# Selective state-space layer: convolution, layer norm, clipped scan, gate, residual output

A Trainium2 kernel in raw Bass, and a series of changes to it. Each change is traced through the code, then its result is given.

The kernel cuts a sequence of 1024 positions into NCH = 32 chunks of 32 steps and pipelines them over k = -2 to 32, the middle ones in a hardware loop unrolled by two. The tensor engine transposes x, runs the input and parameter projections through two alternating PSUM banks and the output projection through `b_ps`, and broadcasts each step's x into four `xb` banks. The scalar engine empties the other PSUM banks, applies Silu, Square, Tanh and Sqrt, and writes `xn`, `d_xn` and the gates. The vector engine runs the clipped recurrence step by step from `w` into the ring `g`, while gpsimd does most convolution sums, normalisation, C weights, gating and the residual add. All order between engines comes from hand-written semaphores: each job on the shared banks counts once on `a_full` and `a_free`, and each DMA adds 16 to the semaphore of its group.

## The inputs

The reference program's inputs, by name, type and shape:

~~~text
x: float32 [4, 1024, 512]
cond_2048: float32 [4, 1024]
L0_cond_W_in: float32 [2048, 512]
L0_cond_W_conv: float32 [1024, 1, 4]
L0_cond_b_conv: float32 [1024]
L0_cond_ln_g: float32 [1024]
L0_cond_ln_b: float32 [1024]
L0_cond_W_xproj: float32 [48, 1024]
L0_cond_W_dt: float32 [16, 16]
L0_cond_b_dt: float32 [16]
L0_cond_A_log: float32 [16]
L0_cond_D: float32 [1024]
L0_cond_W_out: float32 [512, 1024]
~~~

## The kernel

This version passes the check below.

~~~python
from contextlib import ExitStack
import concourse.bass as bass
from concourse import mybir
F32 = mybir.dt.float32
BF16 = mybir.dt.bfloat16
ALU = mybir.AluOpType
ACT = mybir.ActivationFunctionType
P = 128
B, S, DM, DI, NS = 4, 1024, 512, 1024, 16
TAPS = 4
T = 32
NCH = S // T
TOK = B * T
NT = DI // P
KC = DM // P
HALF = DI // 2
GRP = 16
NG = T // GRP
SLOTS = T // 4
RING = 16
XB = 4
SPLIT = 3
XROWS = 2 * SPLIT
XK = XROWS * 4 * B
FIRST, SECOND, LATE = 4, 8, 2
PRM_DMAS = 2 * B
EPS = 1e-5
LIM = 10.0
HIST = TAPS - 1
DMA = 16
XW = 3
V_AT = (3, 4, 6)
PR_AT = (24, 26, 27, 28, 29, 31)
STATS, XT, XR0, PROJ, TOK0, TOK1, XR1, GATE0, GATE1 = range(9)
V_BCONV, V_G, V_B, V_D, V_TEMB, V_ALL = TAPS, TAPS + 1, TAPS + 2, TAPS + 3, TAPS + 4, TAPS + 4 + B
def job(k, place):
    if isinstance(k, int):
        if k == -2:
            return (XT, XR0, XR1).index(place)
        if k == NCH - 2:
            return 9 * k + 12 + (STATS, PROJ, TOK0, TOK1, GATE0, GATE1).index(place)
    return k * 9 + (12 + place)
def job_bank(k, par, place):
    return job(k, place) % 2 if isinstance(k, int) else (par + place) % 2
def build(nc, x, vec, w_in, w_out, w_bc, w_dtx, w_dt, nvec, sel, ident, perm, mask, out):
    with ExitStack() as ctx:
        def sb(name, shape, dt=F32):
            return ctx.enter_context(nc.sbuf_tensor(name, shape, dt))
        def ps(name):
            return ctx.enter_context(nc.psum_tensor(name, [P, 512], F32))
        def sem(name):
            return ctx.enter_context(nc.semaphore(name))
        w_in_s = sb("w_in_s", [P, KC, 2 * DI])
        w_out_s = sb("w_out_s", [P, NT, DM])
        w_proj = sb("w_proj", [P, NT, 32, 3])
        w_dtx_s = sb("w_dtx_s", [NS, NT, P])
        w_dt_s = sb("w_dt_s", [NS, 32])
        vec_s = sb("vec_s", [P, NT, V_ALL])
        nvec_s = sb("nvec_s", [P, 2])
        neg_a = sb("neg_a", [P, 2])
        sel_s = sb("sel_s", [XK, 4, P], BF16)
        ident_s = sb("ident_s", [P, P])
        perm_s = sb("perm_s", [P, P])
        mask_s = sb("mask_s", [P, 8])
        mean_w = sb("mean_w", [P, 32])
        pick_w = sb("pick_w", [P, P])
        ones_w = sb("ones_w", [P, 32])
        zeros = sb("zeros", [P, T])
        conv_bias = sb("conv_bias", [P, NT, B])
        neg_w = sb("neg_w", [P, NT, TAPS])
        w_sum = sb("w_sum", [P, NT, 2])
        x_in = sb("x_in", [P, DM])
        x_t = sb("x_t", [P, 2, KC, TOK])
        taps = [sb(f"taps{q}", [P, 4, TAPS, B, HIST + T]) for q in range(2)]
        cv = [sb(f"cv{q}", [P, 512]) for q in range(2)]
        cv2 = sb("cv2", [P, 512])
        xn = sb("xn", [P, NT, TOK])
        sq = sb("sq", [P, NT, TOK])
        st = sb("st", [P, 3, TOK])
        st_part = sb("st_part", [P, 2 * TOK])
        rs = sb("rs", [P, 2, TOK])
        d_xn = [sb(f"d_xn{i}", [P, NT, TOK]) for i in range(2)]
        gate = [sb(f"gate{i}", [P, NT, TOK]) for i in range(2)]
        pr = sb("pr", [P, TOK])
        x_tok = [sb(f"x_tok{h}", [P, 512]) for h in range(2)]
        rem = sb("rem", [P, 512])
        parts = [sb(f"parts{h}", [P, SPLIT, 512], BF16) for h in range(2)]
        xs = [sb(f"xs{i}", [XK, T // 4, 512], BF16) for i in range(2)]
        prm = sb("prm", [P, 4, T])
        tmp = sb("tmp", [P, 4, T])
        prod = sb("prod", [P, 2, T])
        inv = sb("inv", [P, T])
        cp = sb("cp", [P, T])
        par = [sb(f"par{i}", [P, 3, T]) for i in range(2)]
        cw = [sb(f"cw{g}", [P, 4 * (4 * 32 + 8)]) for g in range(NG)]
        w = sb("w", [P, 512])
        g = sb("g", [P, RING, 512])
        y_row = [sb(f"y_row{i}", [P, 512]) for i in range(2)]
        y_sum = [sb(f"y_sum{i}", [P, 32, GRP]) for i in range(2)]
        yg = [sb(f"yg{i}", [P, NT * B, T]) for i in range(2)]
        x_res = sb("x_res", [P, DM])
        o_sb = [sb(f"o_sb{i}", [P, DM]) for i in range(2)]
        xb = [ps(f"xb{i}") for i in range(XB)]
        y_ps = ps("y_ps")
        a_ps = [ps(f"a_ps{i}") for i in range(2)]
        b_ps = ps("b_ps")
        ident_loaded, first_loaded, second_loaded, late_loaded = sem("ident_loaded"), sem("first_loaded"), sem("second_loaded"), sem("late_loaded")
        x_loaded, res_loaded, prm_loaded, xs_loaded, stored = (
            sem(n) for n in ("x_loaded", "res_loaded", "prm_loaded", "xs_loaded", "stored"))
        a_full, a_free, b_full = (sem(n) for n in ("a_full", "a_free", "b_full"))
        xt_ready, silu_done, sq_done = (sem(n) for n in ("xt_ready", "silu_done", "sq_done"))
        taps_free, conv_step, conv_done = ([sem(f"{n}{q}") for q in range(2)] for n in ("taps_free", "conv_step", "conv_done"))
        var_step, ln_step, ln_done, xn_ready, sq_n_done, dxn_ready, gate_ready = (
            sem(n) for n in ("var_step", "ln_step", "ln_done", "xn_ready", "sq_n_done", "dxn_ready", "gate_ready"))
        pr_ready, tok_ready, hi_ready, rem_ready, mid_ready, lo_ready = (
            sem(n) for n in ("pr_ready", "tok_ready", "hi_ready", "rem_ready", "mid_ready", "lo_ready"))
        th_ready, a_ready, prod_ready, inv_ready, par_ready, cp_ready, cw_ready = (
            sem(n) for n in ("th_ready", "a_ready", "prod_ready", "inv_ready", "par_ready", "cp_ready", "cw_ready"))
        x_bc, x_used, clipped, y_batch, y_rows, y_turned, y_summed, gated, out_rows, out_ready = (
            sem(n) for n in ("x_bc", "x_used", "clipped", "y_batch", "y_rows", "y_turned", "y_summed", "gated", "out_rows", "out_ready"))
        consts_set, w_dt_made, w_dt_ready, bias_step, bias_ready, cw_zero, a_made = (
            sem(n) for n in ("consts_set", "w_dt_made", "w_dt_ready", "bias_step", "bias_ready", "cw_zero", "a_made"))
        partial_full, partial_ready = sem("partial_full"), sem("partial_ready")
        bn_ready, u_ready, var_ready, std_ready, rstd_ready = (sem(n) for n in ("bn_ready", "u_ready", "var_ready", "std_ready", "rstd_ready"))
        def chan(jh):
            return (jh % 2) * HALF + (jh // 2) * P
        def chunks(eng, one):
            first = 3
            for k in range(-2, first):
                one(k, k % 2)
            turns = (NCH - 3 - first) // 2
            with eng.Fori(0, turns) as i:
                one(i * 2 + first, first % 2)
                one(i * 2 + (first + 1), (first + 1) % 2)
            for k in range(first + 2 * turns, NCH + 1):
                one(k, k % 2)
        def at(k, which):
            return isinstance(k, int) and k == which
        def has(k, lo, hi):
            return lo <= k <= hi if isinstance(k, int) else True
        def conv(eng, two, c, quad):
            eng.wait_ge(a_free, job(c - 2, (XR0, XR1)[quad]) + 1)
            if has(c, 1, NCH):
                eng.wait_ge(silu_done, c * 2 + (quad - 1))
            tp, total, step, n = taps[quad], cv[quad], conv_step[quad], c * 4
            by_tap = "p (a b t) -> p a b t"
            eng.tensor_tensor(total[:, :].rearrange(by_tap, a=4, b=B), tp[:, :, 0, :, 0:T], tp[:, :, 1, :, 1:1 + T], ALU.add).then_inc(step, 1)
            eng.tensor_tensor(two[:, :].rearrange(by_tap, a=4, b=B), tp[:, :, 2, :, 2:2 + T], tp[:, :, 3, :, 3:3 + T], ALU.add).then_inc(step, 1)
            eng.wait_ge(step, n + 2)
            eng.tensor_tensor(total[:, :], total[:, :], two[:, :], ALU.add).then_inc(step, 1)
            eng.tensor_copy(tp[:, :, :, :, 0:HIST].rearrange("p a k b t -> p (a k b) t"),
                            tp[:, :, :, :, T:T + HIST].rearrange("p a k b t -> p (a k b) t")).then_inc(taps_free[quad], 1)
            eng.wait_ge(step, n + 3)
            rows = total[:, :].rearrange("p (a t) -> p a t", t=T)
            eng.tensor_tensor(rows, rows, conv_bias[:, 4 * quad:4 * quad + 4, :].rearrange("p a b -> p (a b)").unsqueeze(2)
                              .to_broadcast([P, 16, T]), ALU.add).then_inc(step, 1)
            eng.wait_ge(step, n + 4)
            eng.sem_inc(conv_done[quad], 1)
        block = ctx.enter_context(nc.Block())
        @block.sync
        def _(sp):
            w_rows = w_in.rearrange("(c p) n -> p c n", p=P)
            quad_cols = [[slice(HALF * h + 2 * P * quad, HALF * h + 2 * P * (quad + 1)) for h in range(2)] for quad in range(2)]
            sp.dma_start(x_in[:, :], x[:, 0:T, :]).then_inc(x_loaded, DMA)
            sp.dma_start(ident_s[:, :], ident).then_inc(ident_loaded, DMA)
            for dst, src in ((vec_s[:, :, :], vec), (nvec_s[:, :], nvec)):
                sp.dma_start(dst, src).then_inc(first_loaded, DMA)
            for cols in quad_cols[0]:
                sp.dma_start(w_in_s[:, :, cols], w_rows[:, :, cols]).then_inc(first_loaded, DMA)
            for cols in quad_cols[1]:
                sp.dma_start(w_in_s[:, :, cols], w_rows[:, :, cols]).then_inc(second_loaded, DMA)
            for dst, src in ((w_proj[:, :, :, :], w_bc), (w_dtx_s[:, :, :], w_dtx), (w_dt_s[:, :], w_dt),
                             (sel_s[:, :, :], sel), (perm_s[:, :], perm), (mask_s[:, :], mask)):
                sp.dma_start(dst, src).then_inc(second_loaded, DMA)
            for dst, src in ((w_in_s[:, :, DI:2 * DI], w_rows[:, :, DI:2 * DI]), (w_out_s[:, :, :], w_out)):
                sp.dma_start(dst, src).then_inc(late_loaded, DMA)
            def one(k, kp):
                np_ = (kp + 1) % 2
                def val(v):
                    return v if isinstance(v, int) else sp.snap(v)
                k0, k1, k2, steps = val(k), val(k + 1), val(k + 2), val(k * T)
                lo_h = [val(k * 2 + (3 + h)) for h in range(2)]
                turned = val(job(k, XT) + 1) if has(k, -2, NCH - 3) else None
                at_prev, at_this, at_next = val((k - 1) * T), val(k * T), val((k + 3) * T)
                if has(k, -2, NCH - 4):
                    sp.wait_ge(a_full, turned)
                    sp.dma_start(x_in[:, :], x[:, bass.ds(at_next, T), :]).then_inc(x_loaded, DMA)
                if has(k, -1, NCH - 2):
                    sp.wait_ge(pr_ready, k2)
                    for b in range(B):
                        sp.dma_start(prm[32 * b:32 * b + 32, 0:3, :], pr[0:96, T * b:T * b + T]).then_inc(prm_loaded, DMA)
                        sp.dma_start(prm[32 * b:32 * b + 32, 3, :], pr[96:P, T * b:T * b + T]).then_inc(prm_loaded, DMA)
                    if has(k, 1, NCH):
                        sp.wait_ge(x_bc, steps)
                    for h in range(2):
                        sp.wait_ge(lo_ready, lo_h[h])
                        wide = xs[np_][:, :, :].ap[0][0]
                        for part in range(SPLIT):
                            rows = bass.AP(tensor=xs[np_][:, :, :].tensor, offset=(2 * part + h) * wide,
                                           ap=[[XROWS * wide, 4 * B], [512, T // 4], [1, 512]])
                            sp.dma_start(rows, parts[h][:, part, :]).then_inc(xs_loaded, DMA)
                if has(k, 1, NCH):
                    sp.wait_ge(out_ready, k0)
                    sp.dma_start(out[:, bass.ds(at_prev, T), :], o_sb[np_][:, :]).then_inc(stored, DMA)
                if has(k, 0, NCH - 1):
                    sp.dma_start(x_res[:, :], x[:, bass.ds(at_this, T), :]).then_inc(res_loaded, DMA)
            chunks(sp, one)
            sp.wait_ge(stored, DMA * NCH)
        @block.tensor
        def _(pe):
            def open_job(k, place):
                n = job(k, place)
                if not isinstance(n, int) or n >= 2:
                    pe.wait_ge(a_free, n - 1)
            def in_quad(k, kp, chunk_par, place, quad, col0, s):
                if s == 0:
                    open_job(k, place)
                jh = 4 * quad + s
                for c in range(KC):
                    mm = pe.matmul(a_ps[job_bank(k, kp, place)][:, TOK * s:TOK * s + TOK],
                                   w_in_s[:, c, col0 + chan(jh):col0 + chan(jh) + P],
                                   x_t[:, chunk_par, c, :], start=(c == 0), stop=(c == KC - 1))
                if s == 3:
                    mm.then_inc(a_full, 1)
            def x_transpose(k, kp):
                open_job(k, XT)
                if at(k, -2):
                    pe.wait_ge(ident_loaded, DMA)
                pe.wait_ge(x_loaded, (k + 3) * DMA)
                for c in range(KC):
                    mm = pe.transpose(a_ps[job_bank(k, kp, XT)][:, TOK * c:TOK * c + TOK],
                                      x_in[:, P * c:P * c + P], ident_s[:, :])
                mm.then_inc(a_full, 1)
            def bring_x(k, kp, t):
                q = t // (T // 4)
                if isinstance(k, int) and k == 0 and t < XB:
                    pass
                else:
                    pe.wait_ge(x_used, k * T + (t - XB + 1))
                pe.matmul(xb[t % XB][:, :], sel_s[:, q, :], xs[kp][:, t % (T // 4), :],
                          start=True, stop=True).then_inc(x_bc, 1)
            def contract(k, slot):
                grp, r = slot // 4, slot % 4
                pe.wait_ge(clipped, k * T + 4 * slot + 4)
                if r == 0:
                    if grp == 0:
                        pe.wait_ge(cw_ready, k * 2 + 1)
                    else:
                        pe.wait_ge(cw_ready, k * 2 + 2)
                    if not (isinstance(k, int) and k == 0 and grp == 0):
                        pe.wait_ge(y_rows, k * 2 + grp)
                for c in range(4):
                    t = 4 * slot + c
                    s = 4 * r + c
                    mm = pe.matmul(y_ps[32 * c:32 * c + 32, :], cw[grp][:, 32 * s:32 * s + 32], g[:, t % RING, :],
                                   start=(r == 0), stop=(r == 3), tile_position=(0, 32 * c))
                mm.then_inc(y_batch, 1)
            def y_turn(k, grp):
                pe.wait_ge(y_rows, k * 2 + (grp + 1))
                if grp == 1:
                    pe.wait_ge(y_turned, k * 2 + 1)
                elif not (isinstance(k, int) and k == 0):
                    pe.wait_ge(out_rows, k)
                for j in range(4):
                    mm = pe.transpose(b_ps[:, P * j:P * j + P], y_row[grp][:, P * j:P * j + P], perm_s[:, :])
                mm.then_inc(b_full, 1)
            def out_part(k, kp, quarter):
                if quarter == 0:
                    pe.wait_ge(gated, k * 2 + 2)
                jh = quarter
                mm = pe.matmul(b_ps[:, :], yg[kp][:, B * jh:B * jh + B, :], w_out_s[:, jh, :],
                               start=(jh == 0), stop=(jh == NT - 1))
                if jh == NT - 1:
                    mm.then_inc(b_full, 1)
            def stats_partial(k, kp):
                open_job(k, STATS)
                if at(k, -1):
                    pe.wait_ge(consts_set, 1)
                pe.wait_ge(sq_done, k * 2 + 4)
                for part, src in ((0, xn), (1, sq)):
                    for jh in range(NT):
                        c = jh % 4
                        mm = pe.matmul(a_ps[job_bank(k, kp, STATS)][32 * c:32 * c + 32, TOK * part:TOK * part + TOK],
                                       mean_w[:, :], src[:, jh, :], start=(jh < 4), stop=(jh >= 4), tile_position=(0, 32 * c))
                mm.then_inc(partial_full, 1)
            def stats_total(k, kp):
                pe.wait_ge(partial_ready, k + 2)
                pe.matmul(a_ps[job_bank(k, kp, STATS)][:, 2 * TOK:4 * TOK], pick_w[:, :], st_part[:, :],
                          start=True, stop=True).then_inc(a_full, 1)
            def project(k, kp, part):
                if part == 0:
                    open_job(k, PROJ)
                    pe.wait_ge(sq_n_done, k * 2 + 4)
                    if at(k, -1):
                        pe.wait_ge(w_dt_ready, 1)
                for jh in range(4 * part, 4 * part + 4):
                    for kind in range(4):
                        lhs = w_cols[:, jh, 32 * kind:32 * kind + 32] if kind < 3 else ones_w[:, :]
                        mm = pe.matmul(a_ps[job_bank(k, kp, PROJ)][32 * kind:32 * kind + 32, 0:TOK], lhs,
                                       (xn if kind < 3 else sq)[:, jh, :], start=(jh == 0), stop=(jh == NT - 1),
                                       tile_position=(0, 32 * kind))
                if part == 1:
                    mm.then_inc(a_full, 1)
            w_cols = w_proj[:, :, :, :].rearrange("p a s k -> p a (s k)")
            def to_tokens(k, kp, h):
                place = (TOK0, TOK1)[h]
                open_job(k, place)
                for j in range(4):
                    mm = pe.transpose(a_ps[job_bank(k, kp, place)][:, P * j:P * j + P], xn[:, 2 * j + h, :], ident_s[:, :])
                mm.then_inc(a_full, 1)
            def one(k, kp):
                np_ = (kp + 1) % 2
                scan, front1, front2 = has(k, 0, NCH - 1), has(k, -2, NCH - 3), has(k, -1, NCH - 2)
                back = has(k, 1, NCH)
                for slot in range(SLOTS):
                    for s in range(4):
                        t = 4 * slot + s
                        if scan:
                            if t + XB - 1 < T:
                                bring_x(k, kp, t + XB - 1)
                        if at(k, -1) and t == 6 * 4:
                            pe.wait_ge(xs_loaded, 2 * SPLIT * DMA)
                            for first in range(XB - 1):
                                bring_x(0, 0, first)
                        if t + XB - 1 >= T and has(k, 0, NCH - 2):
                            if t + XB - 1 == T:
                                pe.wait_ge(xs_loaded, (k + 2) * (2 * SPLIT * DMA))
                            bring_x(k + 1, np_, t + XB - 1 - T)
                        if s == 1:
                            if slot == 0 and back:
                                contract(k - 1, SLOTS - 1)
                            if slot > 0 and scan:
                                contract(k, slot - 1)
                        if slot == 0 and s == 0 and front2:
                            stats_partial(k, kp)
                        if slot == 0 and s == 2 and front2:
                            stats_total(k, kp)
                        if slot == 0 and s == 3 and front1:
                            x_transpose(k, kp)
                        if slot == 1 and s == 0 and back:
                            y_turn(k - 1, 1)
                        if slot == 1 and front1:
                            if s == 0:
                                pe.wait_ge(xt_ready, k + 3)
                                if at(k, -2):
                                    pe.wait_ge(first_loaded, FIRST * DMA)
                            in_quad(k, kp, kp, XR0, 0, 0, s)
                        if slot in (2, 5) and back:
                            out_part(k - 1, np_, 4 * (slot == 5) + s)
                        if slot == 3 and s < 2 and front2:
                            project(k, kp, s)
                        if slot == 3 and s >= 2 and front2:
                            to_tokens(k, kp, s - 2)
                        if slot == 4 and s == 0 and at(k, -2):
                            pe.wait_ge(second_loaded, SECOND * DMA)
                        if slot == 5 and s == 0 and at(k, -2):
                            for jh in range(NT):
                                mm = pe.matmul(b_ps[:, 32 * jh:32 * jh + 32], w_dtx_s[:, jh, :], w_dt_s[:, :], start=True, stop=True)
                            mm.then_inc(w_dt_made, 1)
                        if slot == 6 and s == 0 and at(k, -1):
                            pe.wait_ge(late_loaded, LATE * DMA)
                        if slot == 4 and front1:
                            in_quad(k, kp, kp, XR1, 1, 0, s)
                        if slot == 6 and front2:
                            in_quad(k, kp, np_, GATE0, 0, DI, s)
                        if slot == 6 and s == 3 and scan:
                            y_turn(k, 0)
                        if slot == 7 and front2:
                            in_quad(k, kp, np_, GATE1, 1, DI, s)
            chunks(pe, one)
        @block.scalar
        def _(act):
            def take(k, kp, place):
                act.wait_ge(a_full, job(k, place) + 1)
                return a_ps[job_bank(k, kp, place)]
            def start():
                act.wait_ge(first_loaded, FIRST * DMA)
                act.activation(neg_a[:, 0:1], nvec_s[:, 0:1], ACT.Tanh).then_inc(a_made, 1)
                act.wait_ge(a_made, 1)
                act.activation(neg_a[:, 1:2], neg_a[:, 0:1], ACT.Copy, scale=-0.01).then_inc(a_made, 1)
                act.wait_ge(a_made, 2)
            def gates(k, kp, place, quad, chunk_par):
                src = take(k, kp, place)
                if has(k, 1, NCH):
                    act.wait_ge(gated, k * 2)
                act.activation(gate[chunk_par][:, 4 * quad:4 * quad + 4, :].rearrange("p a b -> p (a b)"), src[:, :],
                               ACT.Silu).then_inc(a_free, 1)
            def rows_out(k, grp):
                act.wait_ge(y_batch, k * SLOTS + 4 * (grp + 1))
                if has(k, 1, NCH):
                    act.wait_ge(b_full, k * 3 - (2 if grp == 0 else 1))
                act.activation(y_row[grp][:, :], y_ps[:, :], ACT.Copy).then_inc(y_rows, 1)
            def turned_out(k, grp):
                act.wait_ge(b_full, k * 3 + (grp + 1))
                if has(k, 1, NCH):
                    act.wait_ge(gated, k * 2 + (grp - 1))
                act.activation(y_sum[grp][:, :, :].rearrange("p a t -> p (a t)"), b_ps[:, :], ACT.Copy).then_inc(y_turned, 1)
            def product_out(k, kp):
                act.wait_ge(b_full, k * 3 + 3)
                if has(k, 1, NCH):
                    act.wait_ge(stored, k * DMA)
                act.activation(o_sb[kp][:, :], b_ps[:, :], ACT.Copy).then_inc(out_rows, 1)
            def silu(c, quad):
                act.wait_ge(conv_done[quad], c + 1)
                part = xn[:, 4 * quad:4 * quad + 4, :].rearrange("p a b -> p (a b)")
                act.activation(part, cv[quad][:, :], ACT.Silu).then_inc(silu_done, 1)
                act.wait_ge(silu_done, c * 2 + (quad + 1))
                act.activation(sq[:, 4 * quad:4 * quad + 4, :].rearrange("p a b -> p (a b)"), part,
                               ACT.Square).then_inc(sq_done, 1)
            def times_d(k, np_):
                if has(k, 1, NCH):
                    act.wait_ge(y_summed, k * 2)
                for jh in range(NT):
                    last = act.activation(d_xn[np_][:, jh, :], xn[:, jh, :], ACT.Copy, scale=vec_s[:, jh, V_D:V_D + 1])
                last.then_inc(dxn_ready, 1)
            def tap_products(k, kp, quad):
                src = take(k, kp, (XR0, XR1)[quad])
                act.wait_ge(taps_free[quad], k + 3)
                for d in range(4):
                    for tap in range(TAPS):
                        last = act.activation(taps[quad][:, d, tap, :, HIST:HIST + T],
                                              src[:, TOK * d:TOK * d + TOK].rearrange("p (b t) -> p b t", b=B),
                                              ACT.Copy, scale=vec_s[:, 4 * quad + d, tap:tap + 1])
                last.then_inc(a_free, 1)
            def one(k, kp):
                np_ = (kp + 1) % 2
                scan, front1, front2 = has(k, 0, NCH - 1), has(k, -2, NCH - 3), has(k, -1, NCH - 2)
                back = has(k, 1, NCH)
                if at(k, -1):
                    start()
                if front2:
                    act.wait_ge(partial_full, k + 2)
                    bank = a_ps[job_bank(k, kp, STATS)]
                    act.activation(st_part[:, :], bank[:, 0:2 * TOK], ACT.Copy).then_inc(partial_ready, 1)
                if back:
                    rows_out(k - 1, 1)
                if front2:
                    src = take(k, kp, STATS)
                    act.activation(st[:, 0, :], src[:, 2 * TOK:3 * TOK], ACT.Copy)
                    act.activation(st[:, 1, :], src[:, 2 * TOK:3 * TOK], ACT.Square)
                    act.activation(st[:, 2, :], src[:, 3 * TOK:4 * TOK], ACT.Copy, bias=EPS).then_inc(a_free, 1)
                if front1:
                    src = take(k, kp, XT)
                    act.activation(x_t[:, kp, :, :].rearrange("p a b -> p (a b)"), src[:, :], ACT.Copy).then_inc(xt_ready, 1)
                    act.wait_ge(xt_ready, k + 3)
                    act.sem_inc(a_free, 1)
                if front2:
                    act.wait_ge(var_ready, k + 2)
                    act.activation(rs[:, 1, :], rs[:, 0, :], ACT.Sqrt).then_inc(std_ready, 1)
                if back:
                    turned_out(k - 1, 1)
                if front2:
                    for quad in range(2):
                        act.wait_ge(ln_done, k * 2 + (3 + quad))
                        for jh in range(4 * quad, 4 * quad + 4):
                            last = act.activation(xn[:, jh, :], xn[:, jh, :], ACT.Identity, bias=vec_s[:, jh, V_B:V_B + 1],
                                                  scale=vec_s[:, jh, V_G:V_G + 1])
                        last.then_inc(xn_ready, 1)
                        act.wait_ge(xn_ready, k * 2 + (3 + quad))
                        act.activation(sq[:, 4 * quad:4 * quad + 4, :].rearrange("p a b -> p (a b)"),
                                       xn[:, 4 * quad:4 * quad + 4, :].rearrange("p a b -> p (a b)"),
                                       ACT.Square).then_inc(sq_n_done, 1)
                if front1:
                    tap_products(k, kp, 0)
                if front2:
                    src = take(k, kp, PROJ)
                    if has(k, 0, NCH):
                        act.wait_ge(prm_loaded, (k + 1) * (PRM_DMAS * DMA))
                    act.activation(pr[:, :], src[:, 0:TOK], ACT.Copy).then_inc(pr_ready, 1)
                    act.wait_ge(pr_ready, k + 2)
                    act.sem_inc(a_free, 1)
                    for h in range(2):
                        src = take(k, kp, (TOK0, TOK1)[h])
                        if has(k, 0, NCH):
                            act.wait_ge(lo_ready, k * 2 + (h + 1))
                            act.wait_ge(xs_loaded, (k + 1) * (2 * SPLIT * DMA))
                        act.activation(x_tok[h][:, :], src[:, :], ACT.Copy).then_inc(tok_ready, 1)
                        act.activation(parts[h][:, 0, :], src[:, :], ACT.Copy).then_inc(hi_ready, 1)
                        act.wait_ge(hi_ready, k * 2 + (3 + h))
                        act.wait_ge(tok_ready, k * 2 + (3 + h))
                        act.sem_inc(a_free, 1)
                    if not at(k, -1):
                        times_d(k, np_)
                if scan:
                    rows_out(k, 0)
                if front2:
                    for h in range(2):
                        act.wait_ge(rem_ready, k * 2 + (3 + h))
                        act.activation(parts[h][:, 1, :], x_tok[h][:, :], ACT.Copy).then_inc(mid_ready, 1)
                    act.wait_ge(prm_loaded, (k + 2) * (PRM_DMAS * DMA))
                    act.activation(tmp[:, 2, :], prm[:, 2, :], ACT.Tanh, bias=nvec_s[:, 1:2]).then_inc(th_ready, 1)
                    act.wait_ge(th_ready, k + 2)
                    act.activation(tmp[:, 3, :], tmp[:, 2, :], ACT.Copy, scale=neg_a[:, 1:2], bias=1.0).then_inc(a_ready, 1)
                    act.activation(tmp[:, 1, :], prm[:, 3, :], ACT.Sqrt).then_inc(bn_ready, 1)
                if front1:
                    tap_products(k, kp, 1)
                if at(k, -1):
                    times_d(k, np_)
                    act.wait_ge(dxn_ready, 1)
                if back:
                    product_out(k - 1, np_)
                if front1:
                    silu(k + 2, 0)
                if scan:
                    turned_out(k, 0)
                if front1:
                    silu(k + 2, 1)
                if front2:
                    gates(k, kp, GATE0, 0, np_)
                    gates(k, kp, GATE1, 1, np_)
            chunks(act, one)
        @block.vector
        def _(dve):
            dve.memset(pick_w[:, :], 0.0).then_inc(bias_step, 1)
            dve.wait_ge(bias_step, 1)
            for c in range(4):
                dve.memset(pick_w[32 * c:32 * c + 1, :], 1.0)
            dve.memset(mean_w[:, :], 1.0 / DI)
            dve.memset(zeros[:, :], 0.0)
            dve.memset(g[:, RING - 1, :], 0.0)
            dve.memset(ones_w[:, :], 1.0).then_inc(consts_set, 1)
            dve.wait_ge(first_loaded, FIRST * DMA)
            w_v = vec_s[:, :, 0:TAPS]
            dve.tensor_scalar(neg_w[:, :, :], w_v, -1.0, None, ALU.mult).then_inc(bias_step, 1)
            dve.tensor_tensor(w_sum[:, :, :], w_v[:, :, 0:2], w_v[:, :, 2:4], ALU.add).then_inc(bias_step, 1)
            dve.wait_ge(bias_step, 3)
            for quad in range(2):
                for d in range(4):
                    jh = 4 * quad + d
                    for b in range(B):
                        last = dve.tensor_scalar(taps[quad][:, d, :, b, 0:HIST],
                                                 neg_w[:, jh, :].unsqueeze(2).to_broadcast([P, TAPS, HIST]),
                                                 vec_s[:, jh, V_TEMB + b:V_TEMB + b + 1], None, ALU.mult)
                last.then_inc(taps_free[quad], 1)
            dve.tensor_tensor(w_sum[:, :, 0:1], w_sum[:, :, 0:1], w_sum[:, :, 1:2], ALU.add).then_inc(bias_step, 1)
            dve.wait_ge(bias_step, 4)
            temb = vec_s[:, :, V_TEMB:V_TEMB + B]
            dve.tensor_tensor(conv_bias[:, :, :], temb, w_sum[:, :, 0:1].to_broadcast([P, NT, B]), ALU.mult).then_inc(bias_step, 1)
            dve.wait_ge(bias_step, 5)
            dve.tensor_tensor(conv_bias[:, :, :], conv_bias[:, :, :], vec_s[:, :, V_BCONV:V_BCONV + 1].to_broadcast([P, NT, B]),
                              ALU.add).then_inc(bias_ready, 1)
            def variance(k, piece):
                if piece == 0:
                    dve.wait_ge(a_free, job(k, STATS) + 1)
                    dve.tensor_tensor(rs[:, 0, :], st[:, 2, :], st[:, 1, :], ALU.subtract).then_inc(var_step, 1)
                elif piece == 1:
                    dve.wait_ge(var_step, k + 2)
                    dve.tensor_scalar(rs[:, 0, :], rs[:, 0, :], EPS, None, ALU.max).then_inc(var_ready, 1)
                else:
                    dve.wait_ge(std_ready, k + 2)
                    dve.reciprocal(rs[:, 1, :], rs[:, 1, :]).then_inc(rstd_ready, 1)
            def run_prod(k, kp, piece):
                if piece == 0:
                    dve.wait_ge(a_ready, k + 1)
                    first = isinstance(k, int) and k == 0
                    dve.tensor_tensor_scan(prod[:, kp, :], tmp[:, 3, :], zeros[:, :],
                                           1.0 if first else prod[:, (kp + 1) % 2, T - 1:T], ALU.mult, ALU.add).then_inc(prod_ready, 1)
                elif piece == 1:
                    dve.wait_ge(prod_ready, k + 1)
                    dve.reciprocal(inv[:, :], prod[:, kp, :]).then_inc(inv_ready, 1)
                elif piece == 2:
                    dve.wait_ge(bn_ready, k + 1)
                    dve.scalar_tensor_tensor(out=tmp[:, 0, :], in0=tmp[:, 1, :], scalar=1.0, in1=prm[:, 0, :],
                                             op0=ALU.min, op1=ALU.mult).then_inc(u_ready, 1)
                elif piece == 3:
                    dve.wait_ge(inv_ready, k + 1)
                    dve.tensor_scalar(par[kp][:, 1, :], inv[:, :], LIM, None, ALU.mult)
                elif piece == 4:
                    dve.tensor_scalar(par[kp][:, 2, :], inv[:, :], -LIM, None, ALU.mult)
                else:
                    dve.wait_ge(u_ready, k + 1)
                    dve.tensor_tensor(par[kp][:, 0, :], tmp[:, 0, :], inv[:, :], ALU.mult).then_inc(par_ready, 1)
            def one(k, kp):
                np_ = (kp + 1) % 2
                if not has(k, 0, NCH - 1):
                    if at(k, -2):
                        dve.wait_ge(second_loaded, SECOND * DMA)
                        dve.wait_ge(w_dt_made, 1)
                        dve.tensor_copy(w_proj[:, :, :, 2], b_ps[:, 0:32 * NT].rearrange("p (a b) -> p a b", b=32)).then_inc(w_dt_ready, 1)
                        dve.wait_ge(bias_ready, 1)
                        conv(dve, w, 0, 1)
                    if at(k, -1):
                        for piece in range(3):
                            variance(k, piece)
                        conv(dve, w, 1, 0)
                        for piece in range(6):
                            run_prod(0, 0, piece)
                    return
                first = isinstance(k, int) and k == 0
                for t in range(T):
                    if t % XW == 0:
                        dve.wait_ge(x_bc, k * T + min(t + XW, T))
                    if first and t == 0:
                        dve.wait_ge(par_ready, k + 1)
                    if not (first and t == 0):
                        dve.wait_ge(clipped, k * T + t)
                    dve.scalar_tensor_tensor(out=w[:, :], in0=xb[t % XB][:, :], scalar=par[kp][:, 0, t:t + 1],
                                             in1=g[:, (t - 1) % RING, :], op0=ALU.mult, op1=ALU.add).then_inc(x_used, 1)
                    if has(k, 0, NCH - 2):
                        if t in V_AT:
                            variance(k, V_AT.index(t))
                        if t in PR_AT:
                            run_prod(k + 1, np_, PR_AT.index(t))
                    dve.wait_ge(x_used, k * T + (t + 1))
                    dve.tensor_scalar(g[:, t % RING, :], w[:, :], par[kp][:, 1, t:t + 1], par[kp][:, 2, t:t + 1],
                                      ALU.min, ALU.max).then_inc(clipped, 1)
            chunks(dve, one)
        @block.gpsimd
        def _(pool):
            for i in range(NG):
                last = pool.memset(cw[i][:, :], 0.0)
            last.then_inc(cw_zero, 1)
            pool.wait_ge(cw_zero, 1)
            pool.wait_ge(bias_ready, 1)
            pool.wait_ge(second_loaded, SECOND * DMA)
            def turn_gate(k, kp, grp):
                pool.wait_ge(y_turned, k * 2 + (grp + 1))
                sl = slice(GRP * grp, GRP * grp + GRP)
                if grp == 0:
                    pool.wait_ge(dxn_ready, k + 1)
                pool.tensor_tensor(y_sum[grp][:, :, :], y_sum[grp][:, :, :],
                                   d_xn[kp][:, :, :].rearrange("p a (b t) -> p (a b) t", t=T)[:, :, sl], ALU.add).then_inc(y_summed, 1)
                pool.wait_ge(y_summed, k * 2 + (grp + 1))
                pool.wait_ge(a_free, job(k - 1, GATE1) + 1)
                if has(k, 2, NCH):
                    pool.wait_ge(b_full, k * 3 - 3)
                pool.tensor_tensor(yg[kp][:, :, sl], y_sum[grp][:, :, :],
                                   gate[kp][:, :, :].rearrange("p a (b t) -> p (a b) t", t=T)[:, :, sl],
                                   ALU.mult).then_inc(gated, 1)
            def add_x(k, kp):
                pool.wait_ge(out_rows, k + 1)
                pool.wait_ge(res_loaded, (k + 1) * DMA)
                pool.tensor_tensor(o_sb[kp][:, :], o_sb[kp][:, :], x_res[:, :], ALU.add).then_inc(out_ready, 1)
            def c_weights(k, grp):
                if grp == 0:
                    pool.wait_ge(cp_ready, k + 1)
                if has(k, 1, NCH):
                    pool.wait_ge(y_batch, k * SLOTS - (4 if grp == 0 else 0))
                dst = cw[grp][:, :].rearrange("p (r v) -> p r v", r=4)[:, :, 0:4 * 32]
                dst = dst.rearrange("p r (c m) -> p r c m", c=4)[:, :, :, 0:8]
                src = cp[:, GRP * grp:GRP * grp + GRP].rearrange("p (r c) -> p r c", c=4).unsqueeze(3).to_broadcast([P, 4, 4, 8])
                m = mask_s[:, :].unsqueeze(1).unsqueeze(1).to_broadcast([P, 4, 4, 8])
                pool.tensor_tensor(dst, src, m, ALU.mult).then_inc(cw_ready, 1)
            def center(k):
                pool.wait_ge(a_free, job(k, STATS) + 1)
                for quad in range(2):
                    part = xn[:, 4 * quad:4 * quad + 4, :]
                    pool.tensor_tensor(part, part, st[:, 0:1, :].to_broadcast([P, 4, TOK]), ALU.subtract).then_inc(ln_step, 1)
            def scale(k):
                pool.wait_ge(rstd_ready, k + 2)
                for quad in range(2):
                    part = xn[:, 4 * quad:4 * quad + 4, :]
                    pool.wait_ge(ln_step, k * 2 + (3 + quad))
                    pool.tensor_tensor(part, part, rs[:, 1:2, :].to_broadcast([P, 4, TOK]), ALU.mult).then_inc(ln_done, 1)
            def splits(k):
                for h in range(2):
                    pool.wait_ge(hi_ready, k * 2 + (3 + h))
                    pool.wait_ge(tok_ready, k * 2 + (3 + h))
                    pool.tensor_tensor(x_tok[h][:, :], x_tok[h][:, :], parts[h][:, 0, :], ALU.subtract).then_inc(rem_ready, 1)
                for h in range(2):
                    pool.wait_ge(mid_ready, k * 2 + (3 + h))
                    pool.tensor_tensor(parts[h][:, 2, :], x_tok[h][:, :], parts[h][:, 1, :], ALU.subtract).then_inc(lo_ready, 1)
            def params_b(k, np_):
                pool.wait_ge(prod_ready, k + 2)
                if has(k, 0, NCH):
                    pool.wait_ge(cw_ready, k * 2 + 2)
                pool.tensor_tensor(cp[:, :], prm[:, 1, :], prod[:, np_, :], ALU.mult).then_inc(cp_ready, 1)
            def one(k, kp):
                np_ = (kp + 1) % 2
                scan, front1, front2 = has(k, 0, NCH - 1), has(k, -2, NCH - 3), has(k, -1, NCH - 2)
                if front2:
                    center(k)
                if has(k, 1, NCH):
                    turn_gate(k - 1, np_, 1)
                if scan:
                    c_weights(k, 1)
                if front2:
                    scale(k)
                if has(k, 0, NCH - 3):
                    conv(pool, cv2, k + 2, 0)
                if at(k, -2):
                    conv(pool, cv2, 0, 0)
                if front2:
                    splits(k)
                    params_b(k, np_)
                    c_weights(k + 1, 0)
                if has(k, -1, NCH - 3):
                    conv(pool, cv2, k + 2, 1)
                if has(k, 1, NCH):
                    add_x(k - 1, np_)
                if scan:
                    turn_gate(k, kp, 0)
            chunks(pool, one)
def kernel(x, cond_2048, L0_cond_W_in, L0_cond_W_conv, L0_cond_b_conv, L0_cond_ln_g, L0_cond_ln_b, L0_cond_W_xproj,
           L0_cond_W_dt, L0_cond_b_dt, L0_cond_A_log, L0_cond_D, L0_cond_W_out):
    import ml_dtypes
    import numpy as np
    import concourse.bacc as bacc
    from concourse.bass_utils import run_bass_kernel_spmd
    def tiles(a):
        a = np.asarray(a)
        return np.ascontiguousarray(a.reshape(2, 4, P, -1).transpose(2, 1, 0, 3)).reshape(P, NT, -1)
    w_x = np.asarray(L0_cond_W_xproj)
    bc = tiles(w_x[0:2 * NS].T).reshape(P, NT, 2, NS).transpose(0, 1, 3, 2)
    bc = np.concatenate([bc, np.zeros((P, NT, NS, 1), np.float32)], axis=3)
    dtx = w_x[2 * NS:3 * NS].reshape(NS, 2, 4, P).transpose(0, 2, 1, 3).reshape(NS, NT, P)
    w_dt_t = np.asarray(L0_cond_W_dt).T
    vec = np.concatenate([tiles(L0_cond_W_conv), tiles(L0_cond_b_conv), tiles(L0_cond_ln_g), tiles(L0_cond_ln_b),
                          tiles(L0_cond_D), tiles(np.asarray(cond_2048).T)], axis=2)
    nvec = np.stack([np.tile(np.asarray(L0_cond_A_log), 8), np.tile(np.asarray(L0_cond_b_dt), 8)], axis=1)
    p = np.arange(P)
    batch, half = p // 32, p // 16 % 2
    row = np.arange(XK)
    row_batch, row_q, row_half = row // (4 * XROWS), row // XROWS % 4, row % 2
    sel = ((row_batch[:, None, None] == batch) & (row_half[:, None, None] == half)
           & (row_q[:, None, None] == np.arange(4)[:, None])).astype(ml_dtypes.bfloat16)
    mask = (np.arange(8)[None, :] == (half * 4 + batch)[:, None]).astype(np.float32)
    step_r, step_c, yh, yb = p // 8 % 4, p // 32, p // 4 % 2, p % 4
    perm = (np.arange(P)[None, :] == (yh * 64 + yb * 16 + 4 * step_r + step_c)[:, None]).astype(np.float32)
    arrays = {
        "x_d": np.asarray(x), "vec_d": vec, "w_in_d": np.asarray(L0_cond_W_in).T, "w_out_d": tiles(np.asarray(L0_cond_W_out).T),
        "w_bc_d": np.concatenate([bc, bc], axis=2), "w_dtx_d": dtx,
        "w_dt_d": np.concatenate([w_dt_t, w_dt_t], axis=1), "nvec_d": nvec, "sel_d": sel, "ident_d": np.eye(P, dtype=np.float32),
        "perm_d": perm, "mask_d": mask,
    }
    arrays = {n: np.ascontiguousarray(a) for n, a in arrays.items()}
    nc = bacc.Bacc("TRN2", target_bir_lowering=False, num_devices=1)
    aps = [nc.dram_tensor(n, a.shape, mybir.dt.from_np(a.dtype), kind="ExternalInput").ap() for n, a in arrays.items()]
    out = nc.dram_tensor("out_d", (B, S, DM), F32, kind="ExternalOutput").ap()
    build(nc, *aps, out)
    r = run_bass_kernel_spmd(nc, [arrays], core_ids=[0])
    return r.results[0]["out_d"]
~~~

## The check

Each version is built for the chip and then run in the instruction-level simulator with its race detector on. The run must end, and the outputs must be finite and agree with the reference within bounds. A version can fail by a data race (a PSUM bank conflict among them), a semaphore race, a deadlock, NaN or inf, wrong values, a read of memory that it has not written, or a refusal by the build. The simulator fills memory that was never written with NaN and refuses most reads of bytes that still belong to an earlier tile.

## Change 1, to the kernel above

~~~diff
--- before.py
+++ after.py
@@ -494,9 +494,6 @@
                     act.activation(tmp[:, 1, :], prm[:, 3, :], ACT.Sqrt).then_inc(bn_ready, 1)
                 if front1:
                     tap_products(k, kp, 1)
-                if at(k, -1):
-                    times_d(k, np_)
-                    act.wait_ge(dxn_ready, 1)
                 if back:
                     product_out(k - 1, np_)
                 if front1:
@@ -601,7 +598,6 @@
                             variance(k, V_AT.index(t))
                         if t in PR_AT:
                             run_prod(k + 1, np_, PR_AT.index(t))
-                    dve.wait_ge(x_used, k * T + (t + 1))
                     dve.tensor_scalar(g[:, t % RING, :], w[:, :], par[kp][:, 1, t:t + 1], par[kp][:, 2, t:t + 1],
                                       ALU.min, ALU.max).then_inc(clipped, 1)
             chunks(dve, one)
~~~

The change deletes the times_d call and the dxn_ready wait that the scalar engine runs at k = -1, and the vector engine's x_used wait before each clipping tensor_scalar. Two things are to be checked: whether d_xn[0] is written and dxn_ready reaches k + 1 for each turn_gate, and whether w is completely written before tensor_scalar reads it.

The remaining `times_d` call stands under `if not at(k, -1):`, so it runs for k = 0 to 30. That gives 31 increments of `dxn_ready`, the first with np_ = 1 and so for `d_xn[1]`. `turn_gate` at k = 0 waits for 1, is released by that write and reads `d_xn[0]`, which holds nothing; at k = 31 it asks for 32. This is a fault, but a late one: `turn_gate` first waits on `y_turned`, which needs `y_batch` at 4 and so `clipped` at 16.

The scan breaks on its first step. At k = 0, t = 0, `dve.scalar_tensor_tensor(out=w[:, :]` writes 512 columns and increments `x_used`. Step 0 is in neither `V_AT` nor `PR_AT`, so the next vector instruction is the `tensor_scalar` that reads `w[:, :]`, with no wait between them. The Trainium skill's VectorE page states that the drain between two vector instructions does not make a same-engine read-after-write safe. The read of `w` is unordered with its write, a data race.

Verdict: it fails with a data race.

Result: the version failed with a data race.

~~~text
RaceCondition: Single-core race (core 0)
READ(w) without proper synchronization with prior op WRITE(w) which is DVE instruction #67, but this READ is only synchronized with DVE instructions through #66.
Prior Instruction I-3980 : DVE TensorScalarPtr wait:S[par_ready]>=1 out=[dt.float32@w_set:[[512, 128], [1, 512]]] in=[dt.float32@xb0_set:[[512, 128], [1, 512]], dt.float32@par0_set:[[96, 128], [1, 1]], dt.float32@g_set+7680:[[8192, 128], [1, 512]]] op0=AluOpType.mult reverse0=False op1=AluOpType.add reverse1=False apply_transpose=False is_tensor_scalar_addr=False is_scalar_tensor_tensor=True is_tensor_tensor_scan=False negate_second_output=False  update:S[x_used]++1
[cut]
~~~

## Change 2, to the kernel above

~~~diff
--- before.py
+++ after.py
@@ -22,7 +22,7 @@
 SPLIT = 3
 XROWS = 2 * SPLIT
 XK = XROWS * 4 * B
-FIRST, SECOND, LATE = 4, 8, 2
+FIRST, SECOND, LATE = 5, 8, 2
 PRM_DMAS = 2 * B
 EPS = 1e-5
 LIM = 10.0
@@ -104,7 +104,7 @@
         y_ps = ps("y_ps")
         a_ps = [ps(f"a_ps{i}") for i in range(2)]
         b_ps = ps("b_ps")
-        ident_loaded, first_loaded, second_loaded, late_loaded = sem("ident_loaded"), sem("first_loaded"), sem("second_loaded"), sem("late_loaded")
+        first_loaded, second_loaded, late_loaded = sem("first_loaded"), sem("second_loaded"), sem("late_loaded")
         x_loaded, res_loaded, prm_loaded, xs_loaded, stored = (
             sem(n) for n in ("x_loaded", "res_loaded", "prm_loaded", "xs_loaded", "stored"))
         a_full, a_free, b_full = (sem(n) for n in ("a_full", "a_free", "b_full"))
@@ -162,8 +162,7 @@
             w_rows = w_in.rearrange("(c p) n -> p c n", p=P)
             quad_cols = [[slice(HALF * h + 2 * P * quad, HALF * h + 2 * P * (quad + 1)) for h in range(2)] for quad in range(2)]
             sp.dma_start(x_in[:, :], x[:, 0:T, :]).then_inc(x_loaded, DMA)
-            sp.dma_start(ident_s[:, :], ident).then_inc(ident_loaded, DMA)
-            for dst, src in ((vec_s[:, :, :], vec), (nvec_s[:, :], nvec)):
+            for dst, src in ((ident_s[:, :], ident), (vec_s[:, :, :], vec), (nvec_s[:, :], nvec)):
                 sp.dma_start(dst, src).then_inc(first_loaded, DMA)
             for cols in quad_cols[0]:
                 sp.dma_start(w_in_s[:, :, cols], w_rows[:, :, cols]).then_inc(first_loaded, DMA)
@@ -224,8 +223,6 @@
                     mm.then_inc(a_full, 1)
             def x_transpose(k, kp):
                 open_job(k, XT)
-                if at(k, -2):
-                    pe.wait_ge(ident_loaded, DMA)
                 pe.wait_ge(x_loaded, (k + 3) * DMA)
                 for c in range(KC):
                     mm = pe.transpose(a_ps[job_bank(k, kp, XT)][:, TOK * c:TOK * c + TOK],
@@ -308,6 +305,7 @@
                 for j in range(4):
                     mm = pe.transpose(a_ps[job_bank(k, kp, place)][:, P * j:P * j + P], xn[:, 2 * j + h, :], ident_s[:, :])
                 mm.then_inc(a_full, 1)
+            pe.wait_ge(first_loaded, FIRST * DMA)
             def one(k, kp):
                 np_ = (kp + 1) % 2
                 scan, front1, front2 = has(k, 0, NCH - 1), has(k, -2, NCH - 3), has(k, -1, NCH - 2)
@@ -318,11 +316,7 @@
                         if scan:
                             if t + XB - 1 < T:
                                 bring_x(k, kp, t + XB - 1)
-                        if at(k, -1) and t == 6 * 4:
-                            pe.wait_ge(xs_loaded, 2 * SPLIT * DMA)
-                            for first in range(XB - 1):
-                                bring_x(0, 0, first)
-                        if t + XB - 1 >= T and has(k, 0, NCH - 2):
+                        if t + XB - 1 >= T and has(k, -1, NCH - 2):
                             if t + XB - 1 == T:
                                 pe.wait_ge(xs_loaded, (k + 2) * (2 * SPLIT * DMA))
                             bring_x(k + 1, np_, t + XB - 1 - T)
@@ -342,8 +336,6 @@
                         if slot == 1 and front1:
                             if s == 0:
                                 pe.wait_ge(xt_ready, k + 3)
-                                if at(k, -2):
-                                    pe.wait_ge(first_loaded, FIRST * DMA)
                             in_quad(k, kp, kp, XR0, 0, 0, s)
                         if slot in (2, 5) and back:
                             out_part(k - 1, np_, 4 * (slot == 5) + s)
@@ -407,12 +399,6 @@
                 act.wait_ge(silu_done, c * 2 + (quad + 1))
                 act.activation(sq[:, 4 * quad:4 * quad + 4, :].rearrange("p a b -> p (a b)"), part,
                                ACT.Square).then_inc(sq_done, 1)
-            def times_d(k, np_):
-                if has(k, 1, NCH):
-                    act.wait_ge(y_summed, k * 2)
-                for jh in range(NT):
-                    last = act.activation(d_xn[np_][:, jh, :], xn[:, jh, :], ACT.Copy, scale=vec_s[:, jh, V_D:V_D + 1])
-                last.then_inc(dxn_ready, 1)
             def tap_products(k, kp, quad):
                 src = take(k, kp, (XR0, XR1)[quad])
                 act.wait_ge(taps_free[quad], k + 3)
@@ -479,8 +465,11 @@
                         act.wait_ge(hi_ready, k * 2 + (3 + h))
                         act.wait_ge(tok_ready, k * 2 + (3 + h))
                         act.sem_inc(a_free, 1)
-                    if not at(k, -1):
-                        times_d(k, np_)
+                    if has(k, 1, NCH):
+                        act.wait_ge(y_summed, k * 2)
+                    for jh in range(NT):
+                        last = act.activation(d_xn[np_][:, jh, :], xn[:, jh, :], ACT.Copy, scale=vec_s[:, jh, V_D:V_D + 1])
+                    last.then_inc(dxn_ready, 1)
                 if scan:
                     rows_out(k, 0)
                 if front2:
@@ -494,9 +483,6 @@
                     act.activation(tmp[:, 1, :], prm[:, 3, :], ACT.Sqrt).then_inc(bn_ready, 1)
                 if front1:
                     tap_products(k, kp, 1)
-                if at(k, -1):
-                    times_d(k, np_)
-                    act.wait_ge(dxn_ready, 1)
                 if back:
                     product_out(k - 1, np_)
                 if front1:
@@ -601,7 +587,6 @@
                             variance(k, V_AT.index(t))
                         if t in PR_AT:
                             run_prod(k + 1, np_, PR_AT.index(t))
-                    dve.wait_ge(x_used, k * T + (t + 1))
                     dve.tensor_scalar(g[:, t % RING, :], w[:, :], par[kp][:, 1, t:t + 1], par[kp][:, 2, t:t + 1],
                                       ALU.min, ALU.max).then_inc(clipped, 1)
             chunks(dve, one)
~~~

The change moves the ident_s load and one early tensor-engine wait onto first_loaded with FIRST at 5, folds the k = -1 bring_x and times_d calls into the general paths, and drops the vector engine's x_used wait. Two things are to be checked: whether first_loaded reaches FIRST * DMA with ident_s landed before x_transpose, and whether w is completely written before tensor_scalar reads it.

One loop now loads `ident_s`, `vec_s` and `nvec_s` on `first_loaded`, and the next adds the two `quad_cols[0]` slices. Five DMAs of 16 make 80, which is `FIRST * DMA`. `pe.wait_ge(first_loaded, FIRST * DMA)` stands before the tensor engine's `one`, ahead of every `x_transpose`, and the full count means that all five transfers have landed. This place holds. The moved `bring_x` calls run at t = 29 to 31 of k = -1 behind `xs_loaded` at 96, six DMAs of 16.

In the scan, `dve.scalar_tensor_tensor(out=w[:, :]` writes `w` and increments `x_used`. At k = 0, t = 0 neither `V_AT` nor `PR_AT` puts work after it, so the `tensor_scalar` that reads `w[:, :]` follows directly. Its scalars come from `par[kp]`, ordered by `par_ready`, but the vector engine does not wait for `x_used` to reach 1. Queue position does not order a read after a write on the vector engine, because the drain between two vector instructions is not a data-visibility fence. The read of `w` races with its write on the first step.

Verdict: it fails with a data race.

Result: the version failed with a data race.

~~~text
RaceCondition: Single-core race (core 0)
READ(w) without proper synchronization with prior op WRITE(w) which is DVE instruction #67, but this READ is only synchronized with DVE instructions through #66.
Prior Instruction I-3987 : DVE TensorScalarPtr wait:S[par_ready]>=1 out=[dt.float32@w_set:[[512, 128], [1, 512]]] in=[dt.float32@xb0_set:[[512, 128], [1, 512]], dt.float32@par0_set:[[96, 128], [1, 1]], dt.float32@g_set+7680:[[8192, 128], [1, 512]]] op0=AluOpType.mult reverse0=False op1=AluOpType.add reverse1=False apply_transpose=False is_tensor_scalar_addr=False is_scalar_tensor_tensor=True is_tensor_tensor_scan=False negate_second_output=False  update:S[x_used]++1
[cut]
~~~

## Change 3, to the kernel above

~~~diff
--- before.py
+++ after.py
@@ -22,7 +22,7 @@
 SPLIT = 3
 XROWS = 2 * SPLIT
 XK = XROWS * 4 * B
-FIRST, SECOND, LATE = 4, 8, 2
+FIRST, SECOND, LATE = 5, 8, 2
 PRM_DMAS = 2 * B
 EPS = 1e-5
 LIM = 10.0
@@ -104,7 +104,7 @@
         y_ps = ps("y_ps")
         a_ps = [ps(f"a_ps{i}") for i in range(2)]
         b_ps = ps("b_ps")
-        ident_loaded, first_loaded, second_loaded, late_loaded = sem("ident_loaded"), sem("first_loaded"), sem("second_loaded"), sem("late_loaded")
+        first_loaded, second_loaded, late_loaded = sem("first_loaded"), sem("second_loaded"), sem("late_loaded")
         x_loaded, res_loaded, prm_loaded, xs_loaded, stored = (
             sem(n) for n in ("x_loaded", "res_loaded", "prm_loaded", "xs_loaded", "stored"))
         a_full, a_free, b_full = (sem(n) for n in ("a_full", "a_free", "b_full"))
@@ -162,8 +162,7 @@
             w_rows = w_in.rearrange("(c p) n -> p c n", p=P)
             quad_cols = [[slice(HALF * h + 2 * P * quad, HALF * h + 2 * P * (quad + 1)) for h in range(2)] for quad in range(2)]
             sp.dma_start(x_in[:, :], x[:, 0:T, :]).then_inc(x_loaded, DMA)
-            sp.dma_start(ident_s[:, :], ident).then_inc(ident_loaded, DMA)
-            for dst, src in ((vec_s[:, :, :], vec), (nvec_s[:, :], nvec)):
+            for dst, src in ((ident_s[:, :], ident), (vec_s[:, :, :], vec), (nvec_s[:, :], nvec)):
                 sp.dma_start(dst, src).then_inc(first_loaded, DMA)
             for cols in quad_cols[0]:
                 sp.dma_start(w_in_s[:, :, cols], w_rows[:, :, cols]).then_inc(first_loaded, DMA)
@@ -224,8 +223,6 @@
                     mm.then_inc(a_full, 1)
             def x_transpose(k, kp):
                 open_job(k, XT)
-                if at(k, -2):
-                    pe.wait_ge(ident_loaded, DMA)
                 pe.wait_ge(x_loaded, (k + 3) * DMA)
                 for c in range(KC):
                     mm = pe.transpose(a_ps[job_bank(k, kp, XT)][:, TOK * c:TOK * c + TOK],
@@ -308,6 +305,7 @@
                 for j in range(4):
                     mm = pe.transpose(a_ps[job_bank(k, kp, place)][:, P * j:P * j + P], xn[:, 2 * j + h, :], ident_s[:, :])
                 mm.then_inc(a_full, 1)
+            pe.wait_ge(first_loaded, FIRST * DMA)
             def one(k, kp):
                 np_ = (kp + 1) % 2
                 scan, front1, front2 = has(k, 0, NCH - 1), has(k, -2, NCH - 3), has(k, -1, NCH - 2)
@@ -318,11 +316,7 @@
                         if scan:
                             if t + XB - 1 < T:
                                 bring_x(k, kp, t + XB - 1)
-                        if at(k, -1) and t == 6 * 4:
-                            pe.wait_ge(xs_loaded, 2 * SPLIT * DMA)
-                            for first in range(XB - 1):
-                                bring_x(0, 0, first)
-                        if t + XB - 1 >= T and has(k, 0, NCH - 2):
+                        if t + XB - 1 >= T and has(k, -1, NCH - 2):
                             if t + XB - 1 == T:
                                 pe.wait_ge(xs_loaded, (k + 2) * (2 * SPLIT * DMA))
                             bring_x(k + 1, np_, t + XB - 1 - T)
@@ -342,8 +336,6 @@
                         if slot == 1 and front1:
                             if s == 0:
                                 pe.wait_ge(xt_ready, k + 3)
-                                if at(k, -2):
-                                    pe.wait_ge(first_loaded, FIRST * DMA)
                             in_quad(k, kp, kp, XR0, 0, 0, s)
                         if slot in (2, 5) and back:
                             out_part(k - 1, np_, 4 * (slot == 5) + s)
@@ -407,12 +399,6 @@
                 act.wait_ge(silu_done, c * 2 + (quad + 1))
                 act.activation(sq[:, 4 * quad:4 * quad + 4, :].rearrange("p a b -> p (a b)"), part,
                                ACT.Square).then_inc(sq_done, 1)
-            def times_d(k, np_):
-                if has(k, 1, NCH):
-                    act.wait_ge(y_summed, k * 2)
-                for jh in range(NT):
-                    last = act.activation(d_xn[np_][:, jh, :], xn[:, jh, :], ACT.Copy, scale=vec_s[:, jh, V_D:V_D + 1])
-                last.then_inc(dxn_ready, 1)
             def tap_products(k, kp, quad):
                 src = take(k, kp, (XR0, XR1)[quad])
                 act.wait_ge(taps_free[quad], k + 3)
@@ -479,8 +465,11 @@
                         act.wait_ge(hi_ready, k * 2 + (3 + h))
                         act.wait_ge(tok_ready, k * 2 + (3 + h))
                         act.sem_inc(a_free, 1)
-                    if not at(k, -1):
-                        times_d(k, np_)
+                    if has(k, 1, NCH):
+                        act.wait_ge(y_summed, k * 2)
+                    for jh in range(NT):
+                        last = act.activation(d_xn[np_][:, jh, :], xn[:, jh, :], ACT.Copy, scale=vec_s[:, jh, V_D:V_D + 1])
+                    last.then_inc(dxn_ready, 1)
                 if scan:
                     rows_out(k, 0)
                 if front2:
@@ -494,9 +483,6 @@
                     act.activation(tmp[:, 1, :], prm[:, 3, :], ACT.Sqrt).then_inc(bn_ready, 1)
                 if front1:
                     tap_products(k, kp, 1)
-                if at(k, -1):
-                    times_d(k, np_)
-                    act.wait_ge(dxn_ready, 1)
                 if back:
                     product_out(k - 1, np_)
                 if front1:
~~~

The change puts the ident_s load on first_loaded with FIRST at 5 behind one early tensor-engine wait, and folds the k = -1 bring_x and times_d work into the general paths without the scalar engine's dxn_ready wait. Two things are to be checked: whether first_loaded's DMAs add up to FIRST * DMA, and whether the d_xn copies read xn before silu overwrites it.

Sync issues `ident_s`, `vec_s` and `nvec_s` in one loop and the two `quad_cols[0]` slices in the next, all on `first_loaded`: 5 * 16 = 80, equal to `FIRST * DMA`. They are issued ahead of sync's first wait, so the tensor engine's wait before its chunk loop passes, and the full count puts `ident_s` and the first weight columns in place. The early `bring_x` calls run at t = 29 to 31 of k = -1 behind `xs_loaded` at 96, six DMAs of 16.

At k = -1 the eight `d_xn` copies read `xn` behind the `xn_ready` waits and stand ahead of the Tanh that carries `.then_inc(th_ready, 1)`. The scalar engine then runs `act.wait_ge(th_ready, k + 2)`, and `silu(k + 2, 0)` comes later. The Trainium skill's PSUM page calls the ScalarE queue strict FIFO and says that an attached increment fires on completion. `th_ready` at 1 therefore covers the copies queued before the Tanh, and `xn` is overwritten only after they have read it.

Verdict: it passes the check.

Result: the version passed the check.

## Change 4, to the kernel above

~~~diff
--- before.py
+++ after.py
@@ -496,7 +496,6 @@
                     tap_products(k, kp, 1)
                 if at(k, -1):
                     times_d(k, np_)
-                    act.wait_ge(dxn_ready, 1)
                 if back:
                     product_out(k - 1, np_)
                 if front1:
~~~

The change deletes the scalar engine's wait on dxn_ready after times_d at k = -1 and keeps the times_d call itself. Two things are to be checked: whether the reads of xn in times_d are ordered before silu overwrites xn for the next chunk, and whether turn_gate still reads d_xn[0] only after all of its rows are written.

At k = -1 `times_d` issues eight copies from `xn[:, jh, :]` after the 16 activations of `tap_products(k, kp, 1)`. Next on `xn` comes the Silu of `silu(k + 2, 0)`, which overwrites rows 0 to 3. It waits for `conv_done[0]` at 2, given by a `conv` that started from `a_free` at 6, the end of `tap_products(k, kp, 0)` and so before the copies. The scalar engine's last wait on its own work is `act.wait_ge(th_ready, k + 2)`, which also precedes them. The reads of `xn` are therefore unordered with the Silu's write, a data race.

`turn_gate` at k = 0 keeps `pool.wait_ge(dxn_ready, k + 1)`, and that increment sits on the last of the eight copies, so `d_xn[0]` holds.

On a chip harm is unlikely: on the strict FIFO scalar queue neighbouring ACTIVATEs overlap by about 93 ns, and the copies of rows 4 to 7 stand between the reads of rows 0 to 3 and the write. The check's ordering rule is what breaks.

Verdict: it fails with a data race.

Result: the version failed with a data race.

~~~text
RaceCondition: Single-core race (core 0)
WRITE(xn) without proper synchronization with prior op READ(xn) which is Activation instruction #98, but this WRITE is only synchronized with Activation instructions through #79.
Prior Instruction I-2849 : ACT Activation out=[dt.float32@d_xn0_set:[[1024, 128], [1, 128]]] in=[dt.float32@xn_set:[[1024, 128], [1, 128]], 0, dt.float32@vec_s_set+7:[[96, 128], [1, 1]], 0] func=ActivationFunctionType.Copy 
Current Instruction I-2858 : ACT Activation wait:S[conv_done0]>=2 out=[dt.float32@xn_set:[[1024, 128], [1, 512]]] in=[dt.float32@cv0_set:[[512, 128], [1, 512]], 0, 1, 0] func=ActivationFunctionType.Silu  update:S[silu_done]++1
~~~
